# A change to a kernel

A Trainium2 kernel in raw Bass. Each change is traced through the code before it is run; then its result is given, and at the end why.

## The inputs

The reference program's inputs, by name, type and shape:

~~~text
x: float32 [4, 256, 256]
fside_BxSxS_0: float32 [4, 256, 256]
cond_512: float32 [4, 64]
L0_cond_w: float32 [256]
L0_cond_u: float32 [256]
L0_ffn_router: float32 [256, 8]
L0_ffn_w_up_gate: float32 [8, 256, 352]
L0_ffn_w_down: float32 [8, 176, 256]
L0_ffn_shared_w_up_gate: float32 [256, 1408]
L0_ffn_shared_w_down: float32 [704, 256]
L1_cond_w: float32 [256]
L1_cond_u: float32 [256]
L1_ffn_W_up: float32 [256, 256]
L1_ffn_W_down: float32 [256, 256]
L1_ffn_W_gate: float32 [8, 256]
L1_ffn_W_expert: float32 [256, 256]
~~~

## The kernel

This version passes the check below. Parts that the changes do not touch are left out, as marked.

~~~python
from contextlib import ExitStack
import concourse.bass as bass
from concourse import mybir
F32 = mybir.dt.float32
BF16 = mybir.dt.bfloat16
U32 = mybir.dt.uint32
ALU = mybir.AluOpType
ACT = mybir.ActivationFunctionType
AX = mybir.AxisListType
P = 128
B, T, C = 4, 256, 256
CH = C // P
NT = B * T // P
TB = T // P
E, CAP = 8, 320
I, J = 176, 704
IA = 112
IB = I - IA
# ... lines 19 to 37 stand in the diff
    with ExitStack() as ctx:
        def sb(name, shape, dt=F32):
            return ctx.enter_context(nc.sbuf_tensor(name, shape, dt))
        def sem(name):
            return ctx.enter_context(nc.semaphore(name))
        def sems(name, n):
            return [sem(f"{name}{i}") for i in range(n)]
        k = sb("k", [P, B, CH, T])
        xc = sb("xc", [P, B, CH, T])
        xt = sb("xt", [P, NT, C])
        ek = sb("ek", [P, B, CH, T])
# ... lines 49 to 58 stand in the diff
        zsum = sb("zsum", [P, B])
        gate_t = sb("gate_t", [P, 3, B])
# ... lines 61 to 67 stand in the diff
        mup_s = sb("mup_s", [P, E, CH, 2 * I])
        mdn_s = sb("mdn_s", [IA, E, 2, C])
        ident = sb("ident", [P, P])
        before = sb("before", [P, P], BF16)
        ones = sb("ones", [P, P], BF16)
        iota_e = sb("iota_e", [P, E])
        gate_a = sb("gate_a", [P, 2, CAP])
# ... lines 75 to 81 stand in the diff
        got2 = ekv[:].rearrange("p b c t -> p (b c t)").rearrange("p (k n d) -> p k n d", k=2, n=TB * 2)
        h1, hid1 = (hid[:, i, 0:2 * CH].rearrange("p (k c) t -> p k c t", k=2) for i in range(2))
        l1_s = htok[:].rearrange("p n d -> p (n d)")[:, 0:L1W]
        lg = sb("lg", [P, NT, E])
# ... lines 86 to 96 left out
        put_at = sb("put_at", [P, 2, NT], U32)
# ... lines 98 to 100 left out
        cw = sb("cw", [P, 2, NT])
        top1 = sb("top1", [P, B, TB, 8])
        dtop1 = sb("dtop1", [P, B, TB])
        dth1 = sb("dth1", [P, B, TB])
# ... lines 105 to 113 stand in the diff
        chunks += [("expert", e, j) for e in range(E) for j in range(2)]
        nlate = len(chunks)
        chunks += shared[nearly:]
        nchunks = len(chunks)
# ... lines 118 to 138 stand in the diff
                last = max((i for i in range(c) if b_ in chunk_banks[i]), default=-1)
                need = max(need, last + 1)
            return need
        ld_k, ld_x = sems("ld_k", B), sems("ld_x", B)
        ld_small, ld_cond, ld_router = sem("ld_small"), sem("ld_cond"), sem("ld_router")
        ld_sup, ld_sdn, ld_xt = sems("ld_sup", 3), sem("ld_sdn"), sem("ld_xt")
        ld_mup, ld_mdn = sems("ld_mup", E // 2), sem("ld_mdn")
# ... lines 146 to 163 stand in the diff
        dth_ready = sem("dth_ready")
        put_ready = sem("put_ready")
        routed = sem("routed")
        up_ready = sem("up_ready")
# ... lines 168 to 171 left out
        scattered = sem("scattered")
# ... lines 173 to 179 left out
        q1_ready = sem("q1_ready")
# ... lines 181 to 191 left out
        ex_taken = sem("ex_taken")
        ex_added = sem("ex_added")
# ... lines 194 to 200 left out
        def store_expert(sp, e):
            sp.wait_ge(mo_taken, 2 * (e + 1))
            rows = slots_out[e * CAP:(e + 1) * CAP]
            sp.dma_start(rows[0:2 * P].rearrange("(r p) d -> p r d", p=P), outb[:, e % 2, 0:2]).then_inc(written[e % 2], 16)
            sp.dma_start(rows[2 * P:CAP], outb[0:CAP - 2 * P, e % 2, 2]).then_inc(written[e % 2], 16)
        @block.sync
        def _(sp):
            sp.dma_start(wu_s[:], wu).then_inc(ld_small, 16)
            sp.dma_start(cond_s[:], cond.unsqueeze(0).to_broadcast([P, B, 64])).then_inc(ld_cond, 16)
            sp.dma_start(k[:, 0], k_cm[:, 0]).then_inc(ld_k[0], 16)
            sp.dma_start(xc[:, 0], x_cm[:, 0]).then_inc(ld_x[0], 16)
            sp.dma_start(turn[:, 0, P:], router[:, 0]).then_inc(ld_router, 16)
            sp.dma_start(turn[:, 1, 0:E], router[:, 1]).then_inc(ld_router, 16)
            for b in range(1, B):
                sp.dma_start(k[:, b], k_cm[:, b]).then_inc(ld_k[b], 16)
            sp.dma_start(xc[:, 1], x_cm[:, 1]).then_inc(ld_x[1], 16)
            for i, (a, z) in enumerate(((0, 1024), (1024, 2048), (2048, 2 * CH * J))):
                sp.dma_start(sup_s[:, a:z], sup[:, a:z]).then_inc(ld_sup[i], 16)
            sp.dma_start(xc[:, 2], x_cm[:, 2]).then_inc(ld_x[2], 16)
            sp.dma_start(sdn_s[:, 0:JC], sdn[0:JC * P].rearrange("(j p) d -> p j d", p=P)).then_inc(ld_sdn, 16)
            sp.dma_start(sdn_s[0:JR, JC], sdn[JC * P:J]).then_inc(ld_sdn, 16)
            sp.dma_start(xc[:, 3], x_cm[:, 3]).then_inc(ld_x[3], 16)
            sp.dma_start(xt[:], x_tm).then_inc(ld_xt, 16)
            sp.wait_ge(consts, 1)
            for i in range(10):
                sp.dma_start(slots_in[i * 256:(i + 1) * 256].rearrange("(p r) d -> p (r d)", r=2),
                             zero).then_inc(zeroed, 16)
# ... lines 228 to 230 left out
            sp.dma_start(mdn_s[:, :, 0], mdn[:, 0:IA].rearrange("e i d -> i e d")).then_inc(ld_mdn, 16)
            sp.dma_start(mdn_s[0:IB, :, 1], mdn[:, IA:I].rearrange("e i d -> i e d")).then_inc(ld_mdn, 16)
            for q in range(1, E // 2):
                load_mup(q)
            def load_pair(q):
                if q >= 2:
                    sp.wait_ge(btp_ready, 3 * (q - 1))
                rows = slots_in[q * 2 * CAP:(q + 1) * 2 * CAP].rearrange("(r p) d -> p r d", p=P)
                sp.dma_start(buf[:, q % 2, 0:2], rows[:, 0:2]).then_inc(ld_head[q], 16)
                sp.dma_start(buf[:, q % 2, 2:], rows[:, 2:]).then_inc(ld_buf[q], 16)
            sp.wait_ge(scattered, 16 * 2 * NT)
# ... lines 242 to 249 left out
            for n in range(NT):
                sp.wait_ge(y_done, n + 1)
                sp.dma_start(out[n * P:(n + 1) * P], xt[:, n]).then_inc(stored, 16)
            sp.wait_ge(stored, 16 * NT)
        @block.gpsimd
        def _(pool):
# ... lines 256 to 262 left out
                                    pattern=[[-1, P]], channel_multiplier=1).then_inc(consts, 1)
            for c in range(CH):
                eye = turn[:, c, c * E:c * E + P]
                nc.gpsimd.affine_select(out=eye, in_=zero[:, 0:P], compare_op=ALU.not_equal, fill=1.0, base=0,
# ... lines 267 to 315 stand in the diff
            pool.wait_ge(routed, 1)
            for b in range(B):
                for i in range(TB):
                    for j in range(2):
                        nc.gpsimd.indirect_dma_start(
                            out=got_of(b, j, i), out_offset=None, in_=slots_out,
                            in_offset=bass.IndirectOffsetOnAxis(ap=get_at[:, j, b * TB + i:b * TB + i + 1], axis=0)).then_inc(gathered[b], 16)
            for b in range(1, B - 1):
# ... lines 324 to 330 stand in the diff
            nc.scalar.activation(ew[:, 0], wu_s[:, 0:2], ACT.Exp).then_inc(exp_done, 1)
            act.wait_ge(exp_done, 1)
# ... lines 333 to 355 stand in the diff
                    rows = tp[i][:, 0:2 * (P + E)].rearrange("p (c d) -> p c d", d=P + E)[:, :, 0:P]
                    nc.scalar.copy(htok[:, b * TB + i].rearrange("p (c d) -> p c d", d=P), rows).then_inc(htok_ready, 1)
                for i in range(TB):
                    nc.scalar.copy(lg[:, b * TB + i], tp[i][:, P:P + E]).then_inc(lg_ready, 1)
            def silu(c):
# ... lines 361 to 363 left out
                bank0 = hb[chunk_banks[c][0]]
                kind, _, j = chunks[c]
                if kind == "shared":
                    if j < JC:
                        src, dst = bank0[:, 0:T], gate_a[:, c % 2, 0:T]
                    else:
                        src, dst = bank0[P - JR:P, 0:T], gate_a[0:JR, c % 2, 0:T]
                elif j == 0:
                    src, dst = bank0[0:IA, 0:CAP], gate_a[0:IA, c % 2]
                else:
                    src, dst = bank0[P - IB:P, 0:CAP], gate_a[0:IB, c % 2]
                nc.scalar.activation(dst, src, ACT.Silu).then_inc(silu_ready, 1)
            def take_bufT(t):
# ... lines 377 to 379 left out
                dst = bufT[:, q % 2, :, 2 * i * P:(2 * i + n) * P]
                src = tp[t % 2][:, 0:n * CH * P].rearrange("p (c s) -> p c s", c=CH)
                nc.scalar.copy(dst, src).then_inc(bufT_ready, 1)
            def take_out(e):
# ... lines 384 to 386 left out
                nc.scalar.copy(outb[:, e % 2, 0:2], dn[0][:].rearrange("p (r d) -> p r d", r=2)).then_inc(mo_taken, 1)
                act.wait_ge(mo_ready, 2 * e + 2)
                nc.scalar.copy(outb[0:CAP - 2 * P, e % 2, 2], dn[1][0:CAP - 2 * P, 0:C]).then_inc(mo_taken, 1)
            turned(0)
            for c in range(nearly):
# ... lines 392 to 398 stand in the diff
                        nc.scalar.activation(dth[:, b0 * TB:b1 * TB], dtop[:, b0 * TB:b1 * TB], ACT.Tanh, scale=0.5).then_inc(dth_ready, 1)
            for t in range(3):
                take_bufT(t)
            for e in range(E + 1):
# ... lines 403 to 409 stand in the diff
                    take_bufT(t + 1)
                if e % 2 == 1 and e + 1 < E:
# ... lines 412 to 417 stand in the diff
                act.wait_ge(x1T_ready, b + 1)
                if b >= 2:
                    act.wait_ge(ex_ready, b - 1)
                nc.scalar.activation(h1[:, b % 2], tp[b % 2][:].rearrange("p (c t) -> p c t", c=CH), ACT.Tanh, scale=0.5).then_inc(tanh1_done, 1)
            tanh_x1(0)
            for b in range(B):
# ... lines 424 to 426 left out
                nc.scalar.activation(hid1[:, b % 2], hb[b % 2][:].rearrange("p (c t) -> p c t", c=CH), ACT.Relu).then_inc(hid1_ready, 1)
# ... lines 428 to 430 left out
                nc.scalar.activation(dth1[:, b], dtop1[:, b], ACT.Tanh, scale=0.5).then_inc(dth1_ready, 1)
                if 1 <= b < B - 1:
                    act.wait_ge(rw_ready, b + 1)
# ... lines 434 to 440 stand in the diff
            def tick(ins):
                ticks[0] += 1
                ins.then_inc(vec, 1)
                return ticks[0]
            def after(n):
# ... lines 446 to 518 stand in the diff
                kind, b, j = chunks[c]
                if kind == "shared":
                    if b >= 2:
                        v.wait_ge(sh_ready, b - 1)
                    if j < JC:
                        up, g, dst = banks[0][:, T:2 * T], gate_a[:, c % 2, 0:T], hid[:, b % 2, j]
                    else:
                        up, g, dst = banks[0][0:JR, 0:T], gate_a[0:JR, c % 2, 0:T], hid[0:JR, b % 2, j]
                else:
                    e = b
# ... lines 529 to 537 stand in the diff
                if b == 0:
                    v.wait_ge(ld_xt, 16)
                t = xt[:, b * TB:(b + 1) * TB]
                nc.vector.tensor_tensor(t, dn[b % 2][:].rearrange("p (n d) -> p n d", n=TB), t, ALU.add).then_inc(sh_taken, 1)
            def route(r):
                b0, b1 = ROUNDS[r]
                s = slice(b0 * TB, b1 * TB)
                n = (b1 - b0) * TB
                if r == 0:
                    v.wait_ge(consts, 7 + E)
                for i in range(s.start, s.stop):
                    v.wait_ge(lg_ready, i + 1)
                    last = tick(nc.vector.max(top8[:, i], lg[:, i]))
                after(last)
                for i in range(s.start, s.stop):
                    last = tick(nc.vector.max_index(idx8[:, i], top8[:, i], lg[:, i]))
                nc.vector.tensor_tensor(dtop[:, s], top8[:, s, 0], top8[:, s, 1], ALU.subtract).then_inc(dtop_ready, 1)
                after(last)
                after(tick(nc.vector.tensor_copy(eidx[:, :, s], idx8[:, s, 0:2].rearrange("p n j -> p j n"))))
                iota = iota_e[:].unsqueeze(1).to_broadcast([P, n, E])
                for j in range(2):
                    last = tick(nc.vector.tensor_tensor(oh[:, j, s], eidx[:, j, s].unsqueeze(2).to_broadcast([P, n, E]), iota, ALU.is_equal))
                after(last)
                nc.vector.tensor_tensor(hot[:, s], oh[:, 0, s], oh[:, 1, s], ALU.add).then_inc(hot_ready, 1)
            def place(r):
                b0, b1 = ROUNDS[r]
                s = slice(b0 * TB, b1 * TB)
                v.wait_ge(pos_ready, r + 1)
                counts = tp[0][:, s.start * E:s.stop * E].rearrange("p (n e) -> p n e", e=E)
                for j in range(2):
                    last = tick(nc.vector.tensor_tensor(ohp[:, j, s], counts, oh[:, j, s], ALU.mult))
                after(last)
                after(tick(nc.vector.tensor_reduce(pos[:, :, s], ohp[:, :, s], AX.X, ALU.add)))
                tick(nc.vector.scalar_tensor_tensor(out=slot[:, :, s], in0=eidx[:, :, s], scalar=float(CAP), in1=pos[:, :, s],
                                                    op0=ALU.mult, op1=ALU.add))
                after(tick(nc.vector.tensor_scalar(over[:, :, s], pos[:, :, s], float(CAP), float(2 * SLOTS), ALU.is_ge, ALU.mult)))
                nc.vector.tensor_tensor(put_at[:, :, s], slot[:, :, s], over[:, :, s], ALU.add).then_inc(put_ready, 1)
            def fetch():
                tick(nc.vector.tensor_scalar(posc[:], pos[:], float(CAP - 1), None, ALU.min))
                after(tick(nc.vector.tensor_scalar(valid[:], pos[:], float(CAP), None, ALU.is_lt)))
                tick(nc.vector.scalar_tensor_tensor(out=get_at[:], in0=eidx[:], scalar=float(CAP), in1=posc[:],
                                                    op0=ALU.mult, op1=ALU.add))
                v.wait_ge(dth_ready, len(ROUNDS))
# ... lines 581 to 596 stand in the diff
                hidden(c)
# ... lines 598 to 621 stand in the diff
                v.wait_ge(gathered[b], 16 * 2 * TB)
                if b == 0:
                    v.wait_ge(routed, 1)
                v.wait_ge(sh_taken, b + 1)
                for i in range(TB):
                    n_ = b * TB + i
                    n = tick(nc.vector.scalar_tensor_tensor(out=xt[:, n_], in0=got_of(b, 0, i), scalar=cw[:, 0, n_:n_ + 1],
                                                            in1=xt[:, n_], op0=ALU.mult, op1=ALU.add))
                after(n)
                for i in range(TB):
                    n_ = b * TB + i
                    nc.vector.scalar_tensor_tensor(out=xt[:, n_], in0=got_of(b, 1, i), scalar=cw[:, 1, n_:n_ + 1],
                                                   in1=xt[:, n_], op0=ALU.mult, op1=ALU.add).then_inc(x1_ready, 1)
            def gate_x1(b):
                v.wait_ge(tanh1_done, b + 1)
                for c in range(CH):
                    nc.vector.scalar_tensor_tensor(out=h1[:, b % 2, c], in0=h1[:, b % 2, c], scalar=1.0, in1=euk[:, 1, b, c],
                                                   op0=ALU.add, op1=ALU.mult).then_inc(h1_gated, 1)
# ... lines 640 to 643 left out
            for b in range(B):
# ... lines 645 to 647 left out
                for i in range(TB):
                    n = tick(nc.vector.max(top1[:, b, i], hb[2 + i][:, C:C + E]))
                after(n)
# ... lines 651 to 654 left out
                nc.vector.tensor_tensor(rw[:, b, 2], rw[:, b, 0], rw[:, b, 1], ALU.add).then_inc(rw_ready, 1)
# ... lines 656 to 658 left out
                if direct:
                    v.wait_ge(rw_ready, b + 1)
                    for i in range(TB):
                        n_ = b * TB + i
                        v.wait_ge(x1_ready, n_ + 1)
                        nc.vector.scalar_tensor_tensor(out=xt[:, n_], in0=hb[2 + i][:, 0:C], scalar=rw[:, b, 2, i:i + 1],
                                                       in1=xt[:, n_], op0=ALU.mult, op1=ALU.add).then_inc(ex_taken, 1)
                if 1 <= b < B - 2:
                    combine(b + 2)
                for i in range(TB):
                    n_ = b * TB + i
                    if direct:
                        v.wait_ge(ex_taken, n_ + 1)
                    else:
                        v.wait_ge(ex_added, n_ - TB + 1)
                    v.wait_ge(y_ready, n_ + 1)
                    nc.vector.tensor_tensor(xt[:, n_], dn[i][:, 0:C], xt[:, n_], ALU.add).then_inc(y_done, 1)
        @block.tensor
        def _(pe):
            def mm(dst, w, m, first, last):
                return nc.tensor.matmul(dst, w, m, start=first, stop=last)
            def turn_rows(b):
                pe.wait_ge(h0_ready, b + 1)
                if b >= 1:
                    pe.wait_ge(lg_ready, b * TB)
                for r in range(1, len(ROUNDS)):
                    if b == ROUNDS[r][0]:
                        pe.wait_ge(put_ready, r)
                for i in range(TB):
                    for c in range(CH):
                        at = c * P
                        last = nc.tensor.matmul(tp[i][:, at:at + P + E], xc[:, b, c, i * P:(i + 1) * P], turn[:, c],
                                                start=c == 0, stop=c == CH - 1, skip_group_check=True)
                last.then_inc(htp_ready, 1)
            def shared_up(u):
                _, b, j = chunks[u]
# ... lines 695 to 698 left out
                bank_ = hb[chunk_banks[u][0]]
                for half in range(2 if j < JC else 1):
                    for c in range(CH):
                        wcols = 2 * P if j < JC else 2 * JR
                        at = j * CH * 2 * P + c * wcols + half * P
                        last = mm(bank_[:, half * T:half * T + T], sup_s[:, at:at + P], xc[:, b, c], c == 0, c == CH - 1)
                last.then_inc(up_ready, 1)
# ... lines 706 to 711 stand in the diff
                    pe.wait_ge(sh_taken, b - 1)
                if b == B - 1:
# ... lines 714 to 723 stand in the diff
            def ranks(r):
                b0, b1 = ROUNDS[r]
                n0, n1 = b0 * TB, b1 * TB
                pe.wait_ge(hot_ready, r + 1)
                pe.wait_ge(lg_ready, b1 * TB)
                mm(tp[0][:, n0 * E:n1 * E], before[:], hot[:, n0:n1], True, n1 == 1)
                for n in range(n1 - 1):
                    lo = max(n + 1, n0)
                    last = mm(tp[0][:, lo * E:n1 * E], ones[:], hot[:, n:n + 1].to_broadcast([P, n1 - lo, E]), False, n == n1 - 2)
                last.then_inc(pos_ready, 1)
# ... lines 734 to 736 left out
            for u in range(nearly):
                for b, at in TURN_AT.items():
# ... lines 739 to 741 left out
                for r in range(len(ROUNDS)):
                    if u == RANK_AT[r]:
                        ranks(r)
                if u in DOWN_BEHIND:
                    shared_down(DOWN_BEHIND.index(u))
            def slots_T(t):
# ... lines 748 to 752 left out
                else:
                    pe.wait_ge(put_ready, len(ROUNDS))
                n = min(2, 5 - 2 * i)
                for c in range(CH):
                    for k_ in range(n):
                        at = (c * n + k_) * P
                        last = nc.tensor.transpose(tp[t % 2][:, at:at + P], buf[:, q % 2, 2 * i + k_, c * P:(c + 1) * P], ident[:])
                last.then_inc(btp_ready, 1)
            def expert_up(e):
                pe.wait_ge(ld_mup[e // 2], 16)
                pe.wait_ge(bufT_ready, 3 * (e // 2) + 2 + e % 2)
                for j in range(2):
                    u = nearly + 2 * e + j
                    pe.wait_ge(hid_ready, chunk_before(u))
                    for half in range(2 - j):
                        at, m = (half * IA, IA) if j == 0 else (2 * IA, 2 * IB)
                        for c in range(CH):
                            last = mm(hb[chunk_banks[u][half]][0:m, 0:CAP], mup_s[:, e, c, at:at + m],
                                      bufT[:, (e // 2) % 2, c, (e % 2) * CAP:(e % 2 + 1) * CAP], c == 0, c == CH - 1)
                    last.then_inc(up_ready, 1)
            def expert_down(e):
                if e == 0:
# ... lines 775 to 787 stand in the diff
                slots_T(t)
            for e in range(E + 1):
                turned_pair = e % 2 == 0 and e + 2 < E
# ... lines 791 to 800 left out
            for u in range(nlate, nchunks):
                shared_up(u)
            shared_down(B - 1, range(TB - 1))
            def turn_x1(b):
                if b >= 2:
                    pe.wait_ge(tanh1_done, b - 1)
                for i in range(TB):
                    pe.wait_ge(x1_ready, b * TB + i + 1)
                    for c in range(CH):
                        last = nc.tensor.transpose(tp[b % 2][:, c * T + i * P:c * T + (i + 1) * P], xt[:, b * TB + i, c * P:(c + 1) * P], ident[:])
                last.then_inc(x1T_ready, 1)
# ... lines 812 to 814 left out
            for b in range(B):
# ... lines 816 to 820 left out
                for o in range(CH):
                    for c in range(CH):
                        at = c * C + o * P
                        last = mm(hb[b % 2][:, o * T:(o + 1) * T], l1_s[:, at:at + P], h1[:, b % 2, c], c == 0, c == CH - 1)
                last.then_inc(up1_ready, 1)
                if b + 1 < B:
                    turn_x1(b + 1)
                if b >= 1:
                    pe.wait_ge(ex_taken, b * TB)
                for i in range(TB):
                    for c in range(CH):
                        at = 2 * CH * C + c * (C + E)
                        last = mm(hb[2 + i][:, 0:C + E], h1[:, b % 2, c, i * P:(i + 1) * P], l1_s[:, at:at + C + E], c == 0, c == CH - 1)
                last.then_inc(ex_ready, 1)
# ... lines 835 to 839 left out
                for i in range(TB):
                    for c in range(CH):
                        at = CH * C + c * C
                        last = mm(dn[i][:, 0:C], hid1[:, b % 2, c, i * P:(i + 1) * P], l1_s[:, at:at + C], c == 0, c == CH - 1)
                    last.then_inc(y_ready, 1)
def rev(a):
    return a[:, ::-1]
# ... lines 847 to 885 left out
~~~

## The check

Each version is built for the chip and then run in the instruction-level simulator with its race detector on. The run must end, and the outputs must be finite and agree with the reference within bounds. A version can fail by a data race, a semaphore race, a deadlock, NaN or inf, wrong values, a read of memory that it has not written, or a refusal by the build. The simulator fills memory that was never written with NaN and refuses most reads of bytes that still belong to an earlier tile.

## Change 1, to the kernel above

~~~diff
--- before.py
+++ after.py
@@ -19,19 +19,21 @@
 JC = J // P
 JR = J - JC * P
 SLOTS = E * CAP
+SLOT_TILES = (CAP + P - 1) // P
 EXP30 = 10686474581524.463
 ROUNDS = ((0, 2), (2, 3), (3, 4))
 NCHUNK = JC + 1
 L1W = CH * (3 * C + E)
 SPLIT = 1
-TURN_AT = {1: 6, 2: 11, 3: 14}
-ROUTE_AT = (7, 12, 14)
-RANK_AT = (8, 13, 14)
-STEPS0 = (5, 1, 1, 1, 0, 2, 3, 1, 1, 1, 1, 1, 1, 2, 0)
-STEPS1 = (0, 0, 1, 1, 1, 1, 1, 1, 1, 2, 1, 2, 1, 2, 1, 2, 1, 2, 1, 1, 0)
-CAP1_AT = (14, 15, 16, 17)
+TURN_AT = {1: 5, 2: 9, 3: 14}
+ROUTE_AT = (6, 10, 15)
+RANK_AT = (7, 11, 15)
+STEPS = 6
+STEPS0 = (3, 1, 1, 1, 1, 1, 2, 1, 1, 1, 1, 1, 2, 1)
+STEPS1 = (0, 0, 0, 0, 2, 1, 1, 1, 2, 1, 1, 1, 2, 1, 1, 1, 2, 1, 1, 1, 0)
+GATE_AT = (1, 3)
 DOWN_BEHIND = (7, 13, 18)
-TAKE_BEHIND = (14, 16)
+TAKE_BEHIND = (9, 15)
 def adaln_ffn(nc, x_cm, x_tm, k_cm, cond, wu, router, sup, sdn, mup, mdn, l1w, out):
     slots_in = nc.dram_tensor("slots_in", (SLOTS, C), F32).ap()
     slots_out = nc.dram_tensor("slots_out", (SLOTS, C), F32).ap()
@@ -49,10 +51,10 @@
         ekv = sb("ekv", [P, B, CH, T])
         euk = sb("euk", [P, 2, B, CH, T])
         nf = sb("nf", [P, CH, T])
-        nb = sb("nb", [P, CH, T + 1])
         df = sb("df", [P, CH, T])
-        db = sb("db", [P, CH, T + 1])
-        euv = sb("euv", [P, CH, T])
+        gn = sb("gn", [P, CH, T])
+        gd = sb("gd", [P, CH, T])
+        euv = sb("euv", [P, 2, CH, T])
         htok = sb("htok", [P, NT, C])
         wu_s = sb("wu_s", [P, 4, CH])
         cond_s = sb("cond_s", [P, B, 64])
@@ -61,7 +63,8 @@
         halfp = sb("halfp", [P, B])
         oscale = sb("oscale", [P, B])
         ew = sb("ew", [P, 2, 2, CH])
-        decay = sb("decay", [P, 2, B, CH])
+        rise = sb("rise", [P, 2, B, CH])
+        gain = sb("gain", [P, 2, B, CH])
         turn = sb("turn", [P, CH, P + E])
         sup_s = sb("sup_s", [P, CH * 2 * J])
         sdn_s = sb("sdn_s", [P, NCHUNK, C])
@@ -75,7 +78,7 @@
         hid = sb("hid", [P, 2, NCHUNK, T])
         buf = sb("buf", [P, 2, 5, C])
         bufT = sb("bufT", [P, 2, CH, 2 * CAP])
-        hidm = sb("hidm", [IA, 2, 2, CAP])
+        hidm = sb("hidm", [IA, 2, 2, SLOT_TILES * P])
         outb = sb("outb", [P, 2, 3, C])
         zero = outb[:].rearrange("p k r d -> p (k r d)")[:, 0:512]
         got = ek[:].rearrange("p b c t -> p (b c t)").rearrange("p (k n d) -> p k n d", k=2, n=TB * 2)
@@ -105,9 +108,10 @@
         rw = sb("rw", [P, B, 3, TB])
         def bank(name):
             return ctx.enter_context(nc.psum_tensor(name, [P, 512], F32))
-        hb = [bank(f"hb{i}") for i in range(4)]
+        hb = [bank(f"hb{i}") for i in range(3)] + [bank("dk")]
         dn = [bank(f"dn{i}") for i in range(2)]
         tp = [bank(f"tp{i}") for i in range(2)]
+        decay = hb[3][:, 0:2 * B * CH].rearrange("p (l b c) -> p l b c", l=2, b=B)
         shared = [("shared", b, j) for b in range(B) for j in range(NCHUNK)]
         chunks = shared[:(B - 1) * NCHUNK + SPLIT]
         nearly = len(chunks)
@@ -118,21 +122,17 @@
         chunk_banks, unit = [], 0
         for kind, _, j in chunks:
             n = 2 if kind == "expert" and j == 0 else 1
-            chunk_banks.append([(unit + i) % 4 for i in range(n)])
+            chunk_banks.append([(unit + i) % 3 for i in range(n)])
             unit += n
-        steps1 = [(b, i) for b in range(B) for i in range(7)]
-        plan1 = []
-        for c in range(nlate):
-            n = STEPS1[c - ROUTE_AT[-1]] if c >= ROUTE_AT[-1] else 0
-            plan1.append([steps1.pop(0) for _ in range(n)])
-        plan1.append(steps1)
-        exp_order = [(0, 0), (0, 1), (0, 2), (0, 3), (1, 0), (1, 1), (1, 2), (1, 3)]
-        exp_count, n_exp = {}, 3
-        for l, b in exp_order:
-            n_exp += CH + (l == 0)
-            exp_count[l, b] = n_exp
-        EXP0 = [exp_count[0, b] for b in range(B)]
-        EXP1 = [exp_count[1, b] for b in range(B)]
+        steps0 = [(0, b, i) for b in range(1, B) for i in range(STEPS)]
+        steps1 = [(1, b, i) for b in range(B) for i in range(STEPS)]
+        plan = []
+        for c in range(nlate + 1):
+            n0 = STEPS0[c] if c < len(STEPS0) else 0
+            n1 = STEPS1[c - ROUTE_AT[-1]] if 0 <= c - ROUTE_AT[-1] < len(STEPS1) else 0
+            if c == nlate:
+                n0, n1 = len(steps0), len(steps1)
+            plan.append([steps0.pop(0) for _ in range(n0)] + [steps1.pop(0) for _ in range(n1)])
         def chunk_before(c):
             need = 0
             for b_ in chunk_banks[c]:
@@ -146,18 +146,29 @@
         ld_l1 = sem("ld_l1")
         consts = sem("consts")
         zeroed = sem("zeroed")
+        padded = sem("padded")
         ek_capped = sem("ek_capped")
         capped = sem("capped")
-        prep = sem("prep")
-        scan_ready = sem("scan_ready")
         exp_done = sem("exp_done")
+        ek_done = sem("ek_done")
+        euk_done = sem("euk_done")
+        gain_ready = sem("gain_ready")
+        ekv_ready = sem("ekv_ready")
+        euv_ready = sem("euv_ready")
+        num_ready = sem("num_ready")
+        fwd_done = sem("fwd_done")
+        scaled = sem("scaled")
+        bwd_done = sem("bwd_done")
+        gate_ready = sem("gate_ready")
         tanh_done = sem("tanh_done")
+        oscale_ready = sem("oscale_ready")
         vec = sem("vec")
         h0_ready = sem("h0_ready")
         htp_ready = sem("htp_ready")
         htok_ready = sem("htok_ready")
         lg_ready = sem("lg_ready")
         den_ready = sem("den_ready")
+        q0_ready = sem("q0_ready")
         hot_ready = sem("hot_ready")
         pos_ready = sem("pos_ready")
         dtop_ready = sem("dtop_ready")
@@ -267,49 +278,73 @@
                                         pattern=[[-1, P]], channel_multiplier=1).then_inc(consts, 1)
             nc.gpsimd.affine_select(out=before[:], in_=ones[:], compare_op=ALU.is_ge, fill=0.0, base=-1,
                                     pattern=[[1, P]], channel_multiplier=-1).then_inc(consts, 1)
-            steps = [0]
-            def made(ins):
-                steps[0] += 1
-                ins.then_inc(prep, 1)
-                return steps[0]
-            def add_den(l, b):
-                pool.wait_ge(scan_ready, 8 * (l * B + b) + 4)
-                made(nc.gpsimd.tensor_tensor(df[:], euk[:, l, b], df[:], ALU.add))
-            def add_num(l, b):
-                pool.wait_ge(scan_ready, 8 * (l * B + b) + 8)
-                made(nc.gpsimd.tensor_tensor(nf[:], euv[:] if l == 0 else k[:, b], nf[:], ALU.add))
+            def values(b):
+                pool.wait_ge(ek_capped, b + 1)
+                nc.gpsimd.tensor_tensor(ekv[:, b], ek[:, b], k[:, b], ALU.mult).then_inc(ekv_ready, 1)
+            def bonus(l, b):
+                n = l * B + b
+                pool.wait_ge(capped, n + 1)
+                if n >= 2:
+                    pool.wait_ge(q0_ready, min(n - 1, B))
+                if n >= B + 2:
+                    pool.wait_ge(q1_ready, n - 1 - B)
+                nc.gpsimd.tensor_tensor(euv[:, n % 2], euk[:, l, b], k[:, b], ALU.mult).then_inc(euv_ready, 1)
+            def numerator(l, b):
+                n = l * B + b
+                pool.wait_ge(euv_ready, n + 1)
+                pool.wait_ge(bwd_done, 4 * (n + 1))
+                nc.gpsimd.tensor_tensor(euv[:, n % 2], euv[:, n % 2], nf[:], ALU.add).then_inc(num_ready, 1)
+            def gate_h0(b):
+                pool.wait_ge(num_ready, b + 1)
+                pool.wait_ge(den_ready, CH * (b + 1))
+                nc.gpsimd.tensor_tensor(euv[:, b % 2], euv[:, b % 2], euk[:, 0, b], ALU.mult).then_inc(q0_ready, 1)
+                pool.wait_ge(q0_ready, b + 1)
+                pool.wait_ge(gate_ready, b + 1)
+                nc.gpsimd.tensor_tensor(xc[:, b], xc[:, b], euv[:, b % 2], ALU.mult).then_inc(h0_ready, 1)
+            def scatter(n):
+                for j in range(2):
+                    nc.gpsimd.indirect_dma_start(
+                        out=slots_in, out_offset=bass.IndirectOffsetOnAxis(ap=put_at[:, j, n:n + 1], axis=0),
+                        in_=htok[:, n], in_offset=None, bounds_check=SLOTS - 1, oob_is_err=False).then_inc(scattered, 16)
+            values(0)
+            bonus(0, 0)
+            values(1)
+            pads = (hid[JR:P, :, JC], sdn_s[JR:P, JC], hidm[IB:IA, :, 1], mdn_s[IB:IA, :, 1], hidm[0:IB, :, 1, CAP:], hidm[:, :, 0, CAP:])
+            numerator(0, 0)
+            gate_h0(0)
+            bonus(0, 1)
+            values(2)
+            pool.wait_ge(ekv_ready, 3)
+            for i, pad in enumerate(pads):
+                nc.gpsimd.memset(pad, 0.0).then_inc(padded, 1)
+                pool.wait_ge(padded, i + 1)
+            numerator(0, 1)
+            gate_h0(1)
+            bonus(0, 2)
+            values(3)
+            pool.wait_ge(zeroed, 160)
+            pool.wait_ge(put_ready, 1)
+            pool.wait_ge(htok_ready, 2 * TB)
+            scatter(0)
+            numerator(0, 2)
+            scatter(1)
+            gate_h0(2)
+            bonus(0, 3)
+            scatter(2)
+            scatter(3)
+            numerator(0, 3)
+            gate_h0(3)
+            pool.wait_ge(put_ready, 2)
+            pool.wait_ge(htok_ready, 3 * TB)
+            scatter(4)
+            scatter(5)
+            pool.wait_ge(put_ready, 3)
+            pool.wait_ge(htok_ready, 4 * TB)
+            scatter(6)
+            scatter(7)
             for b in range(B):
-                pool.wait_ge(ek_capped, b + 1)
-                made(nc.gpsimd.tensor_tensor(ekv[:, b], ek[:, b], k[:, b], ALU.mult))
-                if steps[0] > 1:
-                    pool.wait_ge(prep, steps[0] - 1)
-                pool.wait_ge(capped, b + 1)
-                pool.wait_ge(prep, made(nc.gpsimd.tensor_tensor(euv[:], euk[:, 0, b], k[:, b], ALU.mult)))
-                add_den(0, b)
-                add_num(0, b)
-            pool.wait_ge(zeroed, 160)
-            for r, (b0, b1) in enumerate(ROUNDS):
-                pool.wait_ge(put_ready, r + 1)
-                pool.wait_ge(htok_ready, b1 * TB)
-                for n in range(b0 * TB, b1 * TB):
-                    for j in range(2):
-                        nc.gpsimd.indirect_dma_start(
-                            out=slots_in, out_offset=bass.IndirectOffsetOnAxis(ap=put_at[:, j, n:n + 1], axis=0),
-                            in_=htok[:, n], in_offset=None, bounds_check=SLOTS - 1, oob_is_err=False).then_inc(scattered, 16)
-            def help1(c):
-                for b, step in plan1[c]:
-                    if step == 0:
-                        pool.wait_ge(capped, B + b + 1)
-                        pool.wait_ge(prep, made(nc.gpsimd.tensor_tensor(k[:, b], euk[:, 1, b], k[:, b], ALU.mult)))
-                        add_den(1, b)
-                    elif step == 1:
-                        add_num(1, b)
-            for c in range(nearly):
-                help1(c)
-            for e in range(E):
-                help1(nearly + 2 * e)
-                help1(nearly + 2 * e + 1)
-            help1(nlate)
+                bonus(1, b)
+                numerator(1, b)
             pool.wait_ge(written[0], 32 * (E // 2))
             pool.wait_ge(written[1], 32 * (E // 2))
             pool.wait_ge(q1_ready, B)
@@ -324,7 +359,7 @@
                 for i in range(TB):
                     n = b * TB + i
                     pool.wait_ge(ex_taken, n + 1)
-                    nc.gpsimd.tensor_tensor(xt[:, n], euv[:, i], xt[:, n], ALU.add).then_inc(ex_added, 1)
+                    nc.gpsimd.tensor_tensor(xt[:, n], nf[:, i], xt[:, n], ALU.add).then_inc(ex_added, 1)
         @block.scalar
         def _(act):
             act.wait_ge(ld_small, 16)
@@ -333,23 +368,47 @@
             nc.scalar.activation(ew[:, 1], ew[:, 0], ACT.Exp, scale=-1.0).then_inc(exp_done, 1)
             act.wait_ge(vec, 1)
             nc.scalar.activation(gate_t[:, 0], zsum[:], ACT.Exp, scale=-1.0).then_inc(exp_done, 1)
-            def exps(l, b):
-                if l == 0:
-                    act.wait_ge(ld_k[b], 16)
-                    nc.scalar.activation(ek[:, b], k[:, b], ACT.Exp).then_inc(exp_done, 1)
+            def exp_k(b):
+                act.wait_ge(ld_k[b], 16)
+                nc.scalar.activation(ek[:, b], k[:, b], ACT.Exp).then_inc(ek_done, 1)
+            def exp_uk(l, b):
                 for c in range(CH):
-                    nc.scalar.activation(euk[:, l, b, c], k[:, b, c], ACT.Exp, bias=wu_s[:, 2 + l, c:c + 1]).then_inc(exp_done, 1)
-            def tanh_x(b):
+                    nc.scalar.activation(euk[:, l, b, c], k[:, b, c], ACT.Exp, bias=wu_s[:, 2 + l, c:c + 1]).then_inc(euk_done, 1)
+            def gate_x(b):
                 act.wait_ge(ld_x[b], 16)
                 nc.scalar.activation(xc[:, b], xc[:, b], ACT.Tanh, scale=0.5).then_inc(tanh_done, 1)
-            for l, b in exp_order[:3]:
-                exps(l, b)
-            for b in range(2):
-                tanh_x(b)
-            for l, b in exp_order[3:]:
-                exps(l, b)
-            for b in range(2, B):
-                tanh_x(b)
+                act.wait_ge(tanh_done, b + 1)
+                if b == 0:
+                    act.wait_ge(oscale_ready, 1)
+                nc.scalar.activation(xc[:, b], xc[:, b], ACT.Identity, bias=oscale[:, b:b + 1], scale=oscale[:, b:b + 1]).then_inc(gate_ready, 1)
+            def scale_fwd(l, b, part):
+                fwd, dst = ((df, gd), (nf, gn))[part]
+                for c in range(CH):
+                    n = 4 * (l * B + b) + CH * part + c + 1
+                    act.wait_ge(fwd_done, n)
+                    if n > 4:
+                        act.wait_ge(bwd_done, n - 4)
+                    nc.scalar.activation(dst[:, c, 0:T - 1], fwd[:, c, 0:T - 1], ACT.Copy,
+                                         scale=gain[:, l, b, c:c + 1]).then_inc(scaled, 1)
+            def scales(c):
+                for l, b, step in plan[c]:
+                    if step < 2:
+                        scale_fwd(l, b, step)
+            exp_k(0)
+            exp_uk(0, 0)
+            act.wait_ge(gain_ready, 1)
+            scale_fwd(0, 0, 0)
+            exp_k(1)
+            scale_fwd(0, 0, 1)
+            exp_uk(0, 1)
+            exp_k(2)
+            gate_x(0)
+            exp_uk(0, 2)
+            exp_k(3)
+            exp_uk(0, 3)
+            for b in range(B):
+                exp_uk(1, b)
+            gate_x(1)
             def turned(b):
                 act.wait_ge(htp_ready, b + 1)
                 for i in range(TB):
@@ -392,7 +451,10 @@
                 for b, at in TURN_AT.items():
                     if c == at:
                         turned(b)
+                scales(c)
                 silu(c)
+                if c in GATE_AT:
+                    gate_x(2 + GATE_AT.index(c))
                 for r, (b0, b1) in enumerate(ROUNDS):
                     if c == ROUTE_AT[r]:
                         act.wait_ge(dtop_ready, r + 1)
@@ -403,7 +465,9 @@
                 turned_pair = e % 2 == 0 and e + 2 < E
                 t = 3 * (e // 2 + 1)
                 if e < E:
+                    scales(nearly + 2 * e)
                     silu(nearly + 2 * e)
+                    scales(nearly + 2 * e + 1)
                     silu(nearly + 2 * e + 1)
                 if turned_pair:
                     take_bufT(t)
@@ -412,6 +476,7 @@
                     take_bufT(3 * (e + 1) // 2 + 2)
                 if e >= 1:
                     take_out(e - 1)
+            scales(nlate)
             for c in range(nlate, nchunks):
                 silu(c)
             def tanh_x1(b):
@@ -434,7 +499,7 @@
                     for i in range(TB):
                         if b >= 2:
                             act.wait_ge(ex_added, (b - 2) * TB + i + 1)
-                        nc.scalar.activation(euv[:, i], hb[2 + i][:, 0:C], ACT.Copy, scale=rw[:, b, 2, i:i + 1]).then_inc(ex_taken, 1)
+                        nc.scalar.activation(nf[:, i], hb[2 + i][:, 0:C], ACT.Copy, scale=rw[:, b, 2, i:i + 1]).then_inc(ex_taken, 1)
         @block.vector
         def _(v):
             ticks = [0]
@@ -446,73 +511,70 @@
                 v.wait_ge(vec, n)
             v.wait_ge(ld_cond, 16)
             tick(nc.vector.reduce_sum(zsum[:], cond_s[:], AX.X))
-            tick(nc.vector.memset(nb[:, :, T:T + 1], 0.0))
-            tick(nc.vector.memset(db[:, :, T:T + 1], 0.0))
             v.wait_ge(exp_done, 3)
             after(tick(nc.vector.tensor_scalar(gate_t[:, 1], gate_t[:, 0], 1.0, None, ALU.add)))
             after(tick(nc.vector.reciprocal(gate_t[:, 2], gate_t[:, 1])))
             after(tick(nc.vector.tensor_scalar(halfp[:], gate_t[:, 2], 0.5, 0.5, ALU.mult, ALU.add)))
-            def decays(l, b):
-                return tick(nc.vector.tensor_scalar(decay[:, l, b], ew[:, 1, l], halfp[:, b:b + 1], None, ALU.mult))
-            after(decays(0, 0))
-            def scans(src, fwd, bwd, dec, b):
+            after(tick(nc.vector.tensor_tensor(decay, ew[:, 1].unsqueeze(2).to_broadcast([P, 2, B, CH]),
+                                               halfp[:].unsqueeze(1).unsqueeze(3).to_broadcast([P, 2, B, CH]), ALU.mult)))
+            after(tick(nc.vector.tensor_scalar(rise[:], decay, -1.0, 1.0, ALU.mult, ALU.add)))
+            nc.vector.scalar_tensor_tensor(out=gain[:], in0=decay, scalar=1.0, in1=rise[:],
+                                           op0=ALU.add, op1=ALU.mult).then_inc(gain_ready, 1)
+            nc.vector.tensor_scalar(oscale[:], gate_t[:, 2], 0.1, 0.4, ALU.mult, ALU.add).then_inc(oscale_ready, 1)
+            def forward(src, fwd, l, b):
                 for c in range(CH):
-                    d = dec[c].to_broadcast([P, T])
-                    nc.vector.tensor_tensor_scan(fwd[:, c], d, src[:, b, c], 0.0, ALU.mult, ALU.add).then_inc(scan_ready, 1)
-                    nc.vector.tensor_tensor_scan(rev(bwd[:, c, 0:T]), d, rev(src[:, b, c]), 0.0, ALU.mult, ALU.add).then_inc(scan_ready, 1)
-            def both_ways(out, fwd, bwd, dec):
+                    d = decay[:, l, b, c:c + 1].to_broadcast([P, T])
+                    nc.vector.tensor_tensor_scan(fwd[:, c], d, src[:, b, c], 0.0, ALU.mult, ALU.add).then_inc(fwd_done, 1)
+            def backward(both, gained, l, b, first):
                 for c in range(CH):
-                    n = tick(nc.vector.scalar_tensor_tensor(out=out[:, c], in0=bwd[:, c, 1:T + 1], scalar=dec[c],
-                                                            in1=fwd[:, c], op0=ALU.mult, op1=ALU.add))
-                after(n)
+                    v.wait_ge(scaled, first + c)
+                    d = decay[:, l, b, c:c + 1].to_broadcast([P, T - 1])
+                    nc.vector.tensor_tensor_scan(rev(both[:, c, 0:T - 1]), d, rev(gained[:, c, 0:T - 1]), both[:, c, T - 1:T],
+                                                 ALU.mult, ALU.add).then_inc(bwd_done, 1)
             def cap_ek(b):
-                v.wait_ge(exp_done, EXP0[b] - CH)
+                v.wait_ge(ek_done, b + 1)
                 nc.vector.tensor_scalar(ek[:, b], ek[:, b], EXP30, None, ALU.min).then_inc(ek_capped, 1)
             def cap_euk(l, b):
-                v.wait_ge(exp_done, (EXP0, EXP1)[l][b])
+                v.wait_ge(euk_done, CH * (l * B + b + 1))
                 nc.vector.tensor_scalar(euk[:, l, b], euk[:, l, b], EXP30, None, ALU.min).then_inc(capped, 1)
             def wkv(l, b, step):
+                n = l * B + b
                 eu = euk[:, l, b]
-                dec = [decay[:, l, b, c:c + 1] for c in range(CH)]
-                den, num = (df[:], nf[:]) if l == 0 else (ek[:, b], ekv[:, b])
-                den_sum = 4 * b + 3 if l == 0 else 4 * B + 3 * b + 2
                 if step == 0:
-                    if l == 0 and b == 0:
+                    if n == 0:
                         cap_ek(0)
-                    if l == 0:
-                        v.wait_ge(ek_capped, b + 1)
-                    scans(ek, df, db, dec, b)
-                    if l == 0 and b == 0:
+                    v.wait_ge(ek_capped, b + 1)
+                    forward(ek, df, l, b)
+                    if n == 0:
                         cap_euk(0, 0)
                 elif step == 1:
-                    if l == 0:
-                        v.wait_ge(prep, den_sum - 2)
-                    scans(ekv, nf, nb, dec, b)
+                    v.wait_ge(ekv_ready, b + 1)
+                    if n >= 1:
+                        v.wait_ge(num_ready, n)
+                    forward(ekv, nf, l, b)
                     if l == 0 and b + 1 < B:
                         cap_ek(b + 1)
-                        cap_euk(0, b + 1)
                 elif step == 2:
-                    v.wait_ge(prep, den_sum)
-                    both_ways(df, df, db, dec)
-                    nc.vector.tensor_scalar(den, df[:], 1e-8, None, ALU.max).then_inc(den_ready, 1)
+                    backward(df, gd, l, b, 4 * n + 1)
                 elif step == 3:
-                    v.wait_ge(prep, den_sum + 1)
-                    both_ways(num, nf, nb, dec)
-                elif step < 6:
-                    v.wait_ge(den_ready, l * B + b + 1)
-                    half = den[:, step - 4]
-                    after(tick(nc.vector.reciprocal(half, half)))
-                elif l == 0:
-                    after(tick(nc.vector.scalar_tensor_tensor(out=nf[:], in0=nf[:], scalar=oscale[:, b:b + 1],
-                                                              in1=df[:], op0=ALU.mult, op1=ALU.mult)))
-                    v.wait_ge(tanh_done, b + 1)
-                    nc.vector.scalar_tensor_tensor(out=xc[:, b], in0=xc[:, b], scalar=1.0, in1=nf[:],
-                                                   op0=ALU.add, op1=ALU.mult).then_inc(h0_ready, 1)
-                    v.wait_ge(h0_ready, b + 1)
+                    v.wait_ge(bwd_done, 4 * n + CH)
+                    v.wait_ge(capped, n + 1)
+                    v.wait_ge(euv_ready, n + 1)
+                    after(tick(nc.vector.tensor_tensor(eu, eu, df[:], ALU.add)))
+                    after(tick(nc.vector.tensor_scalar(eu, eu, 1e-8, None, ALU.max)))
+                elif step == 4:
+                    backward(nf, gn, l, b, 4 * n + CH + 1)
+                    if n + 1 < 2 * B:
+                        cap_euk((n + 1) // B, (n + 1) % B)
                 else:
-                    nc.vector.scalar_tensor_tensor(out=eu, in0=num, scalar=oscale[:, b:b + 1],
-                                                   in1=den, op0=ALU.mult, op1=ALU.mult).then_inc(q1_ready, 1)
-                    v.wait_ge(q1_ready, b + 1)
+                    for c in range(CH):
+                        nc.vector.reciprocal(eu[:, c], eu[:, c]).then_inc(den_ready, 1)
+                    if l == 1:
+                        v.wait_ge(den_ready, CH * (n + 1))
+                        v.wait_ge(num_ready, n + 1)
+                        nc.vector.scalar_tensor_tensor(out=eu, in0=euv[:, n % 2], scalar=oscale[:, b:b + 1],
+                                                       in1=eu, op0=ALU.mult, op1=ALU.mult).then_inc(q1_ready, 1)
+                        v.wait_ge(q1_ready, b + 1)
             def hidden(c):
                 v.wait_ge(silu_ready, c + 1)
                 banks = [hb[i] for i in chunk_banks[c]]
@@ -529,9 +591,9 @@
                     if e >= 2:
                         v.wait_ge(mo_ready, 2 * (e - 1))
                     if j == 0:
-                        up, g, dst = banks[1][0:IA, 0:CAP], gate_a[0:IA, c % 2], hidm[:, e % 2, 0]
+                        up, g, dst = banks[1][0:IA, 0:CAP], gate_a[0:IA, c % 2], hidm[:, e % 2, 0, 0:CAP]
                     else:
-                        up, g, dst = banks[0][0:IB, 0:CAP], gate_a[0:IB, c % 2], hidm[0:IB, e % 2, 1]
+                        up, g, dst = banks[0][0:IB, 0:CAP], gate_a[0:IB, c % 2], hidm[0:IB, e % 2, 1, 0:CAP]
                 nc.vector.tensor_tensor(dst, up, g, ALU.mult).then_inc(hid_ready, 1)
             def take_shared(b):
                 v.wait_ge(sh_ready, b + 1)
@@ -581,16 +643,11 @@
                 tick(nc.vector.tensor_scalar(cw[:, 0], dth[:], 0.5, 0.5, ALU.mult, ALU.add))
                 after(tick(nc.vector.tensor_scalar(cw[:, 1], dth[:], -0.5, 0.5, ALU.mult, ALU.add)))
                 nc.vector.tensor_tensor(cw[:], cw[:], valid[:], ALU.mult).then_inc(routed, 1)
-            for step in range(7):
+            for step in range(STEPS):
                 wkv(0, 0, step)
-                if step == 1:
-                    tick(nc.vector.tensor_scalar(oscale[:], gate_t[:, 2], 0.1, 0.4, ALU.mult, ALU.add))
-                    for b in range(1, B):
-                        decays(0, b)
-            steps0 = [(0, b, i) for b in range(1, B) for i in range(7)]
             for c in range(nearly):
-                for _ in range(STEPS0[c] if c < len(STEPS0) else 0):
-                    wkv(*steps0.pop(0))
+                for l, b, step in plan[c]:
+                    wkv(l, b, step)
                 for r in range(len(ROUNDS)):
                     if c == ROUTE_AT[r]:
                         route(r)
@@ -598,24 +655,17 @@
                 for r in range(len(ROUNDS)):
                     if c == RANK_AT[r]:
                         place(r)
-                    if c == RANK_AT[r] + 1 and r == len(ROUNDS) - 1:
-                        fetch()
-                if c in CAP1_AT:
-                    cap_euk(1, CAP1_AT.index(c))
-                if c == ROUTE_AT[-1]:
-                    for b in range(B):
-                        decays(1, b)
-                for b, step in plan1[c]:
-                    wkv(1, b, step)
+                        if r == len(ROUNDS) - 1:
+                            fetch()
                 if c in TAKE_BEHIND:
                     take_shared(TAKE_BEHIND.index(c))
             take_shared(B - 2)
             for c in range(nearly, nlate):
+                for l, b, step in plan[c]:
+                    wkv(l, b, step)
                 hidden(c)
-                for b, step in plan1[c]:
-                    wkv(1, b, step)
-            for b, step in plan1[nlate]:
-                wkv(1, b, step)
+            for l, b, step in plan[nlate]:
+                wkv(l, b, step)
             for c in range(nlate, nchunks):
                 hidden(c)
             def combine(b):
@@ -706,6 +756,7 @@
             def shared_down(b, tiles=range(TB)):
                 if b == 0:
                     pe.wait_ge(ld_sdn, 32)
+                    pe.wait_ge(padded, 6)
                 last_chunk = chunks.index(("shared", b, JC))
                 pe.wait_ge(hid_ready, last_chunk)
                 if b >= 2:
@@ -714,10 +765,9 @@
                     pe.wait_ge(mo_taken, 2 * E)
                 for i in tiles:
                     for j in range(NCHUNK):
-                        rows = P if j < JC else JR
                         if j == JC and i == 0:
                             pe.wait_ge(hid_ready, last_chunk + 1)
-                        last = mm(dn[b % 2][:, i * C:(i + 1) * C], hid[0:rows, b % 2, j, i * P:(i + 1) * P], sdn_s[0:rows, j],
+                        last = mm(dn[b % 2][:, i * C:(i + 1) * C], hid[:, b % 2, j, i * P:(i + 1) * P], sdn_s[:, j],
                                   j == 0, j == NCHUNK - 1)
                 if i == TB - 1:
                     last.then_inc(sh_ready, 1)
@@ -775,13 +825,12 @@
                     pe.wait_ge(sh_taken, B - 1)
                     pe.wait_ge(ld_mdn, 32)
                 pe.wait_ge(hid_ready, nearly + 2 * e + 2)
-                for r in range(3):
-                    m = min(P, CAP - r * P)
+                for r in range(SLOT_TILES):
                     if e >= 1 and r != 1:
                         pe.wait_ge(mo_taken, 2 * (e - 1) + (1 if r == 0 else 2))
-                    for j, rows in enumerate((IA, IB)):
-                        last = mm(dn[r // 2][0:m, (r % 2) * C:(r % 2 + 1) * C], hidm[0:rows, e % 2, j, r * P:r * P + m],
-                                  mdn_s[0:rows, e, j], j == 0, j == 1)
+                    for j in range(2):
+                        last = mm(dn[r // 2][:, (r % 2) * C:(r % 2 + 1) * C], hidm[:, e % 2, j, r * P:(r + 1) * P],
+                                  mdn_s[:, e, j], j == 0, j == 1)
                     if r >= 1:
                         last.then_inc(mo_ready, 1)
             for t in range(3):
~~~

### Trace

1. Hunks in order.
- Constants: `TURN_AT`, `ROUTE_AT`, `RANK_AT`, `STEPS0/1`, `GATE_AT`, `TAKE_BEHIND`.
- Buffers: `nb`, `db` go; `gn`, `gd`, `rise`, `gain` and a two-slot `euv` come; `hidm` widens to 384 columns.
- PSUM: `decay` moves into `hb[3]`; chunks rotate over three banks.
- `plan` replaces `plan1`; many semaphores replace `prep` and `scan_ready`.
- Pool: `values`, `bonus`, `numerator`, `gate_h0`, six pads, scatters interleaved. Final adds use `nf`.
- Scalar: `gate_x`, `scale_fwd`, `scales`.
- Vector: forward scan, then a backward scan over the scaled forward result.
- Tensor: full-partition down matmuls.

2. Is the new formula equal to the old? The old sum is S[t]=F[t]+d·B[t+1]. Substituting F[t+1]=dF[t]+x[t+1] gives S[t]-dS[t+1]=(1-d²)F[t], with S[T-1]=F[T-1]. `rise`=1-d and `gain`=(d+1)·rise match. `backward` starts from `both[:, c, T-1:T]` and covers 0..T-2. The bonus term is added after the scan, as `eu+df` and `euv+nf`. The values agree.

3. Operands of `decay`. `ew[:, 1]` is [P,2,CH] and broadcasts to [P,2,B,CH]; `halfp` broadcasts to the same. The output is fp32, which the Trainium skill's PSUM page allows VectorE to write. Each scan has one PSUM tensor (`d`) and an SBUF source, so the limit of one PSUM tensor input holds; the initial value in `backward` is a pointer scalar. Scalar reads `gain` from SBUF, not `decay`. Only Vector touches bank `hb[3]` until the final PE stage.

4. Could PE overwrite `decay` early? Chunks use `% 3`: chunk 18 has bank 0, chunk 19 banks 1 and 2, chunk 20 bank 0, never 3. The tail's `hb[2 + i]` follows `x1_ready`, hence the gathers, hence `pool.wait_ge(q1_ready, B)`, hence the last scan. Ordered.

5. Plan counts. `nearly`=19, `nlate`=35. `STEPS0` sums to 18=3·6, ending at c=13. `STEPS1` begins at c=15, sums to 20 through c=34; four remain for c=35: n=7 steps 2 to 5. Scalar issues `scales(c)` for every c up to 34, and n=7 step 1 falls at c=34, so no scaling is missing.

6. Counts for n=0. Scalar waits `fwd_done` 1,2, then 3,4. Vector waits `scaled` 1,2 in step 2 and 3,4 in step 4. For n=1 these are 5..8, with `bwd_done` 1..4 guarding `gd` and `gn`. For n=7 they are 29..32, guarded by 25..28. Both engines keep the order denominator then numerator, so the thresholds name the right instructions.

7. Is `df` or `nf` overwritten early? Step 3 reads `df` under `after`, before the next step 0. The scaling read of `df` precedes `scaled`, which precedes the backward write. `nf` is read by `numerator`; step 1 of n waits `num_ready` n. Closed by `v.wait_ge(num_ready, n)`.

8. Is `euk` overwritten before `bonus` reads it? Step 3 waits `euv_ready` n+1. Capping precedes through `capped` n+1, reached at step 4 of n-1 (step 0 for n=0). `gate_h0(b)` waits `den_ready` 2(b+1), both reciprocals.

9. The two `euv` slots. `bonus(0,2)` rewrites slot 0 after waiting `q0_ready` 1, while `gate_h0(0)` has a later read of that slot, `xc*euv`, signalled by `h0_ready`. Is that read unordered? After it Pool issues `bonus(0,1)`, and `numerator(0,1)` waits `euv_ready` 2. The Trainium skill calls the GpSimd queue strict FIFO and per-core FIFO, each core handling its own 16 partitions; the instruction whose completion on all cores was awaited follows the read. For slot 1, `gate_h0(1)`'s read precedes `bonus(0,2)`, awaited by `numerator(0,2)` before `bonus(0,3)`. `gate_h0(2)` is covered by `euv_ready` 4 before `bonus(1,0)`, and `gate_h0(3)` by `euv_ready` 5 before `bonus(1,1)`. Layer 1: n=6 waits `q1_ready` 1, which is the Vector read of n=4; n=7 waits 2. The narrow place is ordered.

10. Start-up cycle? Scalar: `exp_k(0)`, `exp_uk(0,0)`, `gain_ready`, `scale_fwd(0,0,0)` needs step 0. `scale_fwd(0,0,1)` needs step 1, needing `ekv_ready` 1 from `values(0)`. `cap_ek(1)` needs `ek_done` 2, issued before that scale. Step 4's `cap_euk(0,1)` needs `euk_done` 4; Scalar reaches it freely. `gate_h0(0)` needs `gate_ready` 1, whose `oscale_ready` Vector has already issued. `turned(0)` then passes, and `scales(0)` serves n=1 steps 0,1 before Vector's step 2.

11. Middle trips. c=5: `turned(1)` needs `h0_ready` 2; `den_ready` 4 came at c=3. Step 1 of n=2 needs `num_ready` 2, whose backward was at c=2. c=7: `place(0)` gives `put_ready` 1, which Pool awaits only after `bonus(0,2)` and `values(3)`, so c=6 step 3 is served. c=9: `turned(2)` needs `den_ready` 6 from c=8. c=12 step 3 needs `euv_ready` 4, behind scatters needing only round 0. c=14: `turned(3)` needs `den_ready` 8 from c=13 and `gate_ready` 4 from c=3. c=15: `route(2)` precedes `hidden(15)` and `place(2)`, so `ranks(2)` is fed. No cycle appears.

12. Layer 1: c=21 step 3 needs `euv_ready` 5; Pool reaches `bonus(1,0)` after `put_ready` 3 (c=15). c=31 needs `euv_ready` 7, with `q1_ready` 1 from c=23. `take_shared(0)` at 9 follows down at 7; at 15 follows 13. Both pass.

13. Pads. JR=64, IB=64, IA=112. `hid[64:128,:,5]` and `sdn_s[64:128,5]` cover the missing K rows. `hidm[64:112,:,1]` covers all 384 columns; the other two fill columns 320..383 for j=1 and j=0. `mdn_s[64:112,:,1]` covers weights. Every byte that the full matmuls read is written, and the DMA and Vector writes are disjoint from pads. `pe.wait_ge(padded, 6)` precedes the first `shared_down`; expert matmuls follow on PE. The output of 256 columns stays within a bank.

14. Reuse of `nf[:, i]` at the end follows `rw_ready`, after `q1_ready`; `nf[:, i]` holds 256=C elements. `ek` and `ekv` are gathered into only after `q1_ready` B, and that follows all scans. SBUF grows about 3 KiB to about 188 KB, far below 208 KiB.

15. `oscale` is read by Vector in layer 1 without its own wait, but many later Vector completions have been awaited by `after`, on a strict FIFO engine. `Identity` takes `[P,1]` bias and scale, legal for ScalarE.

16. Waits in lines 695-698 and 812-820 are unseen. No fault follows from the printed lines. The riskiest new access is the rewrite of `euv[n % 2]`, closed by `pool.wait_ge(euv_ready, n + 1)` in the intervening `numerator`. The forecast is a pass.

Verdict before the run: it passes the check (chance of passing: 80 in 100).

### Result

The version passed the check.

## Why change 1 passed

A near version failed with a data race:

~~~text
RaceCondition: Serialization hazard (Pool instruction with Q7 core 4 writing SBUF partitions 64-79 then Pool instruction with Q7 core 0 writing SBUF partitions 64-79): the earlier instruction is Pool instruction #28 and engine Pool is only synchronized with Pool instructions through #25 when the current instruction issues; two Q7 cores both reading, or both writing, the same 16 SBUF partitions at the same time can corrupt data and hang the Pool engine (seen on trn2 hardware). Make the Pool engine wait for the earlier instruction's completion before it issues the current one.
Earlier instruction:
[cut]
~~~

From that version to this one:

~~~diff
--- before.py
+++ after.py
@@ -315,4 +315,5 @@
             bonus(0, 1)
             values(2)
+            pool.wait_ge(ekv_ready, 3)
             for i, pad in enumerate(pads):
                 nc.gpsimd.memset(pad, 0.0).then_inc(padded, 1)
~~~

The riskiest place is the first pad. A Pool compute instruction counts its Q7 cores from its operand's start partition (settled rule, in line with the message). `values(2)` writes `ekv[:, 2]` from partition 0, so core 4 writes partitions 64-79. The first pad, `hid[JR:P, :, JC]`, starts at JR = 64, so there core 0 writes 64-79. Queue order does not order different cores; the GPSIMD page says consecutive Pool instructions are no barrier.

`pool.wait_ge(ekv_ready, 3)` is met only when `values(2)` has completed on all cores. Each core takes its shares in order, so `bonus(0, 1)` and the last multiply of `gate_h0(0)` are finished too. Inside the loop `pool.wait_ge(padded, i + 1)` does the same between pads and before `numerator(0, 1)`.

The near version lacks only the first wait. Its message names core 4 writing, then core 0 writing, 64-79, with Pool synchronized through #25 and the earlier instruction #28. The likely pair is `values(2)` and the first memset: the multiply awaited by `pool.wait_ge(q0_ready, b + 1)` would be #25, followed by the `xc` multiply, `bonus(0, 1)` and `values(2)` as #28. The hazard is real on trn2; the passing version on a chip was not run.

The trace in hindsight. The forecast was right, but the trace never reached the riskiest place. Step 13 checks the pads for coverage and the PE wait `padded`, and says nothing of which core writes partition 64 or of `pool.wait_ge(ekv_ready, 3)`. Step 9 relies on "each core handling its own 16 partitions", which holds for the operands it treats, all starting at partition 0, but not across the pads. Step 16 therefore names `euv` as the riskiest access and passes over the pads.

The recounts of plan, banks and semaphores hold. The growth in step 14 recounts to 3120 bytes; its total of "about 188 KB" rests on partly left-out allocations. Step 16 admits unseen PE waits; the result settles those for the simulator.

To carry over. When a change adds a Pool instruction whose operand starts at a partition other than 0, next to Pool work starting at 0, count the Q7 cores from each start partition and find a completion wait between the two wherever different cores touch the same 16 partitions.
